# A change to a kernel

A Trainium2 kernel in raw Bass. Each change is traced through the code before it is run; then its result is given, and at the end why.

## The inputs

From the reference program:

~~~python
kernel_name = 'mk_seq_preln_d1_jaxref_r4_f7f46e'
_drawn_inputs = setup_inputs
def setup_inputs(seed: int=0):
    np.random.seed(seed)
    _w = jnp.asarray
    def _L0_attn_setup():
        import jax, jax.numpy as jnp
        import numpy as np
        B, S, D, N = (16, 512, 256, 16)
        key = jax.random.key(seed)
        ks = jax.random.split(key, 8)
        sc = lambda d: 1.0 / np.sqrt(d)
        return {'x': jax.random.normal(ks[0], (B, S, D), jnp.float32), 'WA': jax.random.normal(ks[1], (N, D), jnp.float32) * sc(D), 'WB': jax.random.normal(ks[2], (N, D), jnp.float32) * sc(D), 'WC': jax.random.normal(ks[3], (D, N), jnp.float32) * sc(N), 'WD': jax.random.normal(ks[4], (D, D), jnp.float32) * sc(D), 'bD': jax.random.normal(ks[5], (D,), jnp.float32) * 0.01, 'Wg': jax.random.normal(ks[6], (D, D), jnp.float32) * sc(D), 'bg': jax.random.normal(ks[7], (D,), jnp.float32) * 0.01}
    _L0_attn_in = _L0_attn_setup()
    def _L0_ffn_setup():
        import jax, jax.numpy as jnp
        import numpy as np
        B, S, H = (2, 512, 256)
        E, K, F_EXP, F_SHARED = (16, 2, 128, 256)
        key = jax.random.key(seed)
        ks = jax.random.split(key, 9)
        sc = 1.0 / np.sqrt(H)
        scf = 1.0 / np.sqrt(F_EXP)
        scfs = 1.0 / np.sqrt(F_SHARED)
        return {'x': jax.random.normal(ks[0], (B, S, H), dtype=jnp.float32), 'router_w': jax.random.normal(ks[1], (H, E), dtype=jnp.float32) * sc, 'gate_w': jax.random.normal(ks[2], (E, H, F_EXP), dtype=jnp.float32) * sc, 'up_w': jax.random.normal(ks[3], (E, H, F_EXP), dtype=jnp.float32) * sc, 'down_w': jax.random.normal(ks[4], (E, F_EXP, H), dtype=jnp.float32) * scf, 'shared_gate_w': jax.random.normal(ks[5], (H, F_SHARED), dtype=jnp.float32) * sc, 'shared_up_w': jax.random.normal(ks[6], (H, F_SHARED), dtype=jnp.float32) * sc, 'shared_down_w': jax.random.normal(ks[7], (F_SHARED, H), dtype=jnp.float32) * scfs}
    _L0_ffn_in = _L0_ffn_setup()
    _d = {'L0_attn_x': _L0_attn_in['x'], 'L0_attn_WA': _L0_attn_in['WA'], 'L0_attn_WB': _L0_attn_in['WB'], 'L0_attn_WC': _L0_attn_in['WC'], 'L0_attn_WD': _L0_attn_in['WD'], 'L0_attn_bD': _L0_attn_in['bD'], 'L0_attn_Wg': _L0_attn_in['Wg'], 'L0_attn_bg': _L0_attn_in['bg'], 'L0_ffn_router_w': _L0_ffn_in['router_w'], 'L0_ffn_gate_w': _L0_ffn_in['gate_w'], 'L0_ffn_up_w': _L0_ffn_in['up_w'], 'L0_ffn_down_w': _L0_ffn_in['down_w'], 'L0_ffn_shared_gate_w': _L0_ffn_in['shared_gate_w'], 'L0_ffn_shared_up_w': _L0_ffn_in['shared_up_w'], 'L0_ffn_shared_down_w': _L0_ffn_in['shared_down_w']}
    _x0 = _d['L0_attn_x']
    _d['L0_attn_x'] = jax.random.normal(jax.random.fold_in(jax.random.key(seed), 1), (16, 512, 256), dtype=_x0.dtype)
    del _x0
    return _d
def setup_inputs(seed=0):
    import zlib
    import numpy as np
    out = dict(_drawn_inputs(seed))
    spreads = {}
    factors = {'L0_attn_bD': 7.758, 'L0_attn_bg': 8.0}
    for name, (base, spread) in spreads.items():
        noise = np.random.default_rng([zlib.crc32(name.encode()), seed]).standard_normal(out[name].shape)
        drawn = base * np.exp(spread * noise) if base else spread * noise
        out[name] = jnp.asarray(drawn.astype(out[name].dtype))
    for name, factor in factors.items():
        out[name] = (out[name] * factor).astype(out[name].dtype)
    return out
~~~

## The kernel

This version passes the check below. Parts that the changes do not touch are left out, as marked.

~~~python
from contextlib import ExitStack
import concourse.bass as bass
from concourse import mybir
ALU = mybir.AluOpType
ACT = mybir.ActivationFunctionType
AX_X = mybir.AxisListType.X
F32 = mybir.dt.float32
F32R = mybir.dt.float32r
BF16 = mybir.dt.bfloat16
I32 = mybir.dt.int32
U32 = mybir.dt.uint32
P = 128
EPS = 1e-5
RSQRT_SEED = 1597463007.0
def preln_gated_scan_and_routed_experts(nc, x, wa_t, wb_t, wc_t, wgd_t, bias, router_w, gate_w, up_w, down_w,
                                        shared_gu, shared_down, out):
    B, S, D = x.shape
    N = wa_t.shape[1]
    E = router_w.shape[1]
    F = gate_w.shape[2]
    TOP = 2
    T = B * S
    KC = D // P
    J = S // P
    REGION = T + P
    ROWS = E // 2 * REGION
    HALF = 2 * (-(-(T // P + E - 1) // 8) * 4)
    PAIRS = HALF
    TILES = 2 * PAIRS
    GU = KC * 2 * F
    NOWHERE = 2 ** 30
    W = 16
    SLOTS = 4
    RING = 8
# ... lines 35 to 37 left out
    best_rows = nc.dram_tensor("best_rows", (ROWS, META1), F32, kind="Internal").ap()
    second_rows = nc.dram_tensor("second_rows", (ROWS, ROW - H2), F32, kind="Internal").ap()
    sums = nc.dram_tensor("sums", (ROWS, D), F32, kind="Internal").ap()
    x_blocks = x.rearrange("b (j p) d -> p b j d", p=P)
    out_rows = out.rearrange("b s d -> (b s) d")
    with ExitStack() as ctx:
        def sb(name, shape, dt=F32):
            return ctx.enter_context(nc.sbuf_tensor(name, shape, dt))
        def psum(name, shape, dt=F32):
            return ctx.enter_context(nc.psum_tensor(name, shape, dt))
        def sem(name):
            return ctx.enter_context(nc.semaphore(name))
        ring = sb("ring", [P, SLOTS * J, ROW])
# ... lines 51 to 69 left out
        wd_hi = sb("wd_hi", [P, E, D], F32R)
        part_a = ctx.enter_context(ExitStack())
        def sb_a(name, shape, dt=F32):
            return part_a.enter_context(nc.sbuf_tensor(name, shape, dt))
        raw_w = sb_a("raw_w", [P, E, GU])
        raw_down = sb_a("raw_down", [P, E, D])
# ... lines 76 to 116 left out
        def staged(b, size, at=0):
            return late[:, b * 4 * D + at:b * 4 * D + at + size]
# ... lines 119 to 126 left out
        w_lo = sb("w_lo", [P, E, GU], F32R)
        wd_lo = sb("wd_lo", [P, E, D], F32R)
        w_hi = sb("w_hi", [P, E, GU], F32R)
# ... lines 130 to 155 left out
        raw_down_in = sem("raw_down_in")
        w_hi_ready = sem("w_hi_ready")
        w_lo_ready = sem("w_lo_ready")
        wd_hi_ready = sem("wd_hi_ready")
        wd_lo_ready = sem("wd_lo_ready")
# ... lines 161 to 211 left out
        sent1 = [sem(f"sent1{i}") for i in range(4)]
# ... lines 213 to 233 left out
        NEWTON = 12
        EXPONENT = 2 ** 23
        PASSES = ((0, 0), (0, 1), (1, 0))
        gate_bank, up_bank, shared_out, c_bank = (dn, dn), (cb, gu), (dn, cb), (gu, cb)
        block = ctx.enter_context(nc.Block())
        def wait_apart(eng, semaphore, value):
            eng.wait_ge(semaphore, value)
            eng.nop(nofuse=True)
        def known(s, least):
            return not isinstance(s, int) or s >= least
        def half_steps(eng, half):
            for s in range(-1, 4):
                half(s, s % 4, s // 4)
            with eng.Fori(1, B // 4 - 1) as i:
                for m in range(4):
                    half(4 * i + m, m, i)
            for s in range(B - 4, B + 1):
                half(s, s % 4, s // 4)
        def has_front(s):
            return not isinstance(s, int) or s + 1 < B
        def has_back(s):
            return not isinstance(s, int) or 0 <= s < B
        def gu_bank(p):
            return zv[p][:].rearrange("q (h w) -> q h w", h=2)
        @block.sync
        def _(sp):
            def load_x(b, m, n):
                if known(b, SLOTS):
                    wait_apart(sp, xc_ready, 2 * (b - SLOTS) + 2)
                sp.dma_start(xs[:, J * m:J * m + J, :], x_blocks[:, b, :, :]).then_inc(x_in[m], W)
            def load_expert(e):
                gate_up = raw_w[:, bass.ds(e, 1), :].rearrange("q e (c g f) -> q e c g f", c=KC, g=2)[:, 0]
                sp.dma_start(gate_up[:, :, 0, :], gate_w[e].rearrange("(c q) f -> q c f", q=P)).then_inc(raw_w_in, W)
                sp.dma_start(gate_up[:, :, 1, :], up_w[e].rearrange("(c q) f -> q c f", q=P)).then_inc(raw_w_in, W)
                sp.dma_start(raw_down[:, bass.ds(e, 1), :], down_w[e][:, None, :]).then_inc(raw_down_in, W)
            load_x(0, 0, 0)
            sp.dma_start(raw_wgd.rearrange("q (c n) -> q c n", c=KC), wgd_t.rearrange("(c q) n -> q c n", q=P)).then_inc(
# ... lines 271 to 287 left out
            def fill(rows, at, end, semaphore):
                regions = rows.rearrange("(g r) d -> r g d", r=REGION)
                nowhere = fill_rows[:, None, at:end].to_broadcast([P, E // 2, end - at])
                sp.dma_start(regions[0:P], nowhere).then_inc(semaphore, W)
                sp.dma_start(regions[REGION - P:REGION], nowhere).then_inc(semaphore, W)
# ... lines 293 to 302 left out
            for e in range(B - 4, B):
                load_expert(e)
            fill(sums, 0, D, sums_filled)
            wait_apart(sp, tab_ready, 2)
            for m in range(SLOTS):
                wait_apart(sp, sent0[m], W * J * B // SLOTS)
                wait_apart(sp, sent1[m], W * J * B // SLOTS)
            regs = [sp.alloc_register(f"row_reg{m}") for m in range(8)]
            def starts_of(first):
                sp.load(regs, starts[0:1, bass.ds(first, 8)])
                return [sp.snap(r, min_val=0, max_val=ROWS - P) for r in regs]
            def load_best(q, r, at):
                for h in range(2):
                    sp.dma_start(ring[:, 2 * r + h, 0:META1], best_rows[bass.ds(at[h], P), :]).then_inc(rows_in[r], W)
            def load_second(q, r, at):
                for h in range(2):
                    sp.dma_start(ring[:, 2 * r + h, H2:ROW], second_rows[bass.ds(at[h], P), :]).then_inc(rows_in[r], W)
            def load_sums(q, r, at):
                for h in range(2):
                    sp.dma_start(ring[:, 2 * r + h, 0:D], sums[bass.ds(at[h], P), :]).then_inc(sums_in[r], W)
            for i in range(2):
                at = starts_of(8 * i)
                for m in range(4):
                    load_best(4 * i + m, 4 * i + m, at[2 * m:2 * m + 2])
            with sp.Fori(1, HALF // 16) as i:
                for g in range(2):
                    at = starts_of(16 * i + 8 * g)
                    for m in range(4):
                        wait_apart(sp, by_sent[4 * g + m], 2 * W * i)
                        load_best(8 * i + 4 * g + m, 4 * g + m, at[2 * m:2 * m + 2])
            n = HALF // 16
            for g in range(2):
                at = starts_of(P + 8 * g)
                for m in range(4):
                    wait_apart(sp, by_sent[4 * g + m], 2 * W * n)
                    load_second(8 * n + 4 * g + m, 4 * g + m, at[2 * m:2 * m + 2])
            for g in range(2):
                at = starts_of(P + 8 * g)
# ... lines 341 to 352 left out
        def _(pe):
            def transposes(bank, at, src, sem_, n=1):
                for k, s in enumerate(src):
                    last = pe.transpose(bank[:, at + P * k:at + P * k + P], s, ident[:])
                last.then_inc(sem_, n)
            def three_passes(dst, lhs, rhs, depth=KC):
                steps = [(a, b, c) for a, b in PASSES for c in range(depth)]
                for m, (a, b, c) in enumerate(steps):
                    last = pe.matmul(dst, lhs(a, c), rhs(b, c), start=m == 0, stop=m == len(steps) - 1)
                return last
            def shared_down_of(k, j):
                if j == 0:
                    pe.wait_ge(innerT_ready, 2 * k + 2)
                at = (j % 2) * D
                three_passes(shared_out[j // 2][:, at:at + D], lambda a, c: innerT[a][:, c, j * P:(j + 1) * P],
                             lambda b, c: wshd[b][:, c, :]).then_inc(dn_done, 1)
            def front_transposes(b, g):
                pe.wait_ge(xn_ready, J * b + 2 * g + 2)
                transposes(tr[g], 0, [xn[:, 2 * g + h, c * P:(c + 1) * P] for h in range(2) for c in range(KC)], t1_done)
            def half(s, m, n):
# ... lines 373 to 377 left out
                def gates(g):
                    if g:
                        pe.wait_ge(gate_ready, 2 * f + 1)
                    elif known(f, 1):
                        pe.wait_ge(gate_ready, 2 * f)
                    projected(zv[0], 0, g).then_inc(z_done, 1)
                def less_dx(g):
                    if g:
                        pe.wait_ge(gated_ready, 2 * f + 1)
                    elif known(f, 1):
                        pe.wait_ge(gated_ready, 2 * f)
                    projected(zv[1], D, g)
                def projected(bank, at, g):
                    two = bank[:].rearrange("q (j d) -> q j d", j=2)
                    pe.matmul(two, ones[:], bias_parts[:, None, at:at + D].to_broadcast([P, 2, D]), start=True, stop=False)
                    for h in range(2):
                        rows = slice((2 * g + h) * P, (2 * g + h + 1) * P)
                        for a, b in PASSES:
                            for c in range(KC):
                                end = pe.matmul(two[:, h], xT[a][:, c, rows], wgd[b][:, c, at:at + D], start=False,
                                                stop=at == 0 and h == 1 and (a, b, c) == (1, 0, KC - 1))
                    return end
# ... lines 400 to 415 left out
                def ranks_of(b):
                    pe.wait_ge(chosen_ready, b + 1)
                    ranks = misc[:, 0:J * TOP * E].rearrange("q (j k e) -> q j k e", j=J, k=TOP)
                    pe.matmul(ranks, earlier[:], chosen[:], start=True, stop=False)
                    for j in range(J - 1):
                        pe.matmul(ranks[:, j + 1:J], ones[:], chosen[:, j:j + 1].to_broadcast([P, J - 1 - j, TOP, E]),
                                  start=False, stop=False)
                    for j in range(J):
                        last = pe.matmul(ranks, ones[:], chosen_sum[:, j:j + 1].to_broadcast([P, J, TOP, E]),
                                         start=False, stop=j == J - 1)
                    last.then_inc(rank_done, 1)
                def shared_gate(c):
                    if c:
                        pe.wait_ge(silu_ready, 2 * k + 1)
                    elif known(k, 1):
                        pe.wait_ge(shared_added, 2 * k - 1)
                    three_passes(gate_bank[c][:], lambda a, i: wsh[a][:, i, c * P:(c + 1) * P],
                                 lambda b, i: h2T[b][:, i, :]).then_inc(gate_done, 1)
                def shared_up(c):
                    if front:
                        pe.wait_ge(c_ready, 2 * f + 2 - c)
                    elif c:
                        pe.wait_ge(inner_ready, 2 * k)
                    else:
                        pe.wait_ge(shared_added, 2 * k)
                    three_passes(up_bank[c][:], lambda a, i: wsh[a][:, i, D + c * P:D + (c + 1) * P],
                                 lambda b, i: h2T[b][:, i, :]).then_inc(up_done, 1)
                def back_transposes(g):
                    pe.wait_ge(h2_ready, J * k + 2 * g + 2)
                    if not front:
                        pe.wait_ge(h2T_ready, 2 * k + g - 1)
                    transposes(tr[g], 0, [ring[:, J * m + 2 * g + h, H2 + c * P:H2 + (c + 1) * P]
                                          for h in range(2) for c in range(KC)], t2_done)
# ... lines 449 to 524 left out
            for c in range(4, 8):
                last = pe.matmul(zv[0][:, (c - 4) * P:(c - 3) * P], table_cols[:, c:c + 1].to_broadcast([P, P]), ident[:],
                                 start=True, stop=True)
            last.then_inc(count_done, 1)
            gate_up_w = [w.rearrange("q e w -> q (e w)") for w in (w_hi[:], w_lo[:])]
            down_parts = [w.rearrange("q e d -> q (e d)") for w in (wd_hi[:], wd_lo[:])]
            btr, bgu, bth, bdn = (tr[0], tr[1]), (zv[0], zv[1]), (cb, misc), (gu, dn)
            regs = [pe.alloc_register(f"weight_reg{k}") for k in range(12)]
            def rows_transposed(q, r, n):
                p = r % 2
                pe.wait_ge(rows_in[r], 2 * W * (n + 1))
                if known(q, 2):
                    pe.wait_ge(bx_lo, q - 1)
                transposes(btr[p], 0, [ring[:, 2 * r + h, H2 + c * P:H2 + (c + 1) * P]
                                       for h in range(2) for c in range(KC)], bt_done)
            def gate_up(q, p, at):
                pe.wait_ge(bx_lo, q + 1)
                if known(q, 2):
                    pe.wait_ge(binner, q - 1)
                for h in range(2):
                    last = three_passes(bgu[p][:, h * 2 * F:(h + 1) * 2 * F],
                                        lambda a, c: bx[a][:, p, (h * KC + c) * P:(h * KC + c + 1) * P],
                                        lambda b, c: gate_up_w[b][:, bass.ds(at[h] * 2 + c * 2 * F, 2 * F)])
                last.then_inc(bgu_done, 1)
            def inner_turned(q, p):
                pe.wait_ge(binner, q + 1)
                if known(q, 2):
                    pe.wait_ge(bh_ready, q - 1)
                transposes(bth[p], 0, [b_inner[:, p, h * F:(h + 1) * F] for h in range(2)], bth_done)
            def down(q, p, at):
                pe.wait_ge(bh_ready, q + 1)
                if known(q, 2):
                    pe.wait_ge(by_ready, q - 1)
                for h in range(2):
                    last = three_passes(bdn[p][:, h * D:(h + 1) * D], lambda a, c: b_innerT[a][:, p, h * P:(h + 1) * P],
                                        lambda b, c: down_parts[b][:, bass.ds(at[h], D)], depth=1)
                last.then_inc(bdn_done, 1)
            def eight_pairs(i, last=False):
                for g in range(2):
                    first = isinstance(i, int) and i == 0 and g == 0
# ... lines 565 to 568 left out
                    for m in range(4):
# ... lines 570 to 576 left out
                        if first and m == 0:
                            pe.wait_ge(w_lo_ready, E // 2)
                            pe.wait_ge(wd_lo_ready, E // 4)
                        gate_up(q, m % 2, at[here:here + 2])
                        if known(q, 2):
# ... lines 582 to 593 left out
        def _(act):
            def normalise(dst, src, col, done):
                act.activation(dst, src, ACT.Identity, scale=rstd[:, col:col + 1],
                               bias=shift[:, col:col + 1]).then_inc(done, 1)
            def turned_out(dst, bank, g, done):
                act.activation(dst[:, :, g * 2 * P:(g + 1) * 2 * P].rearrange("q c (h t) -> q h c t", h=2),
                               bank[:].rearrange("q (h c t) -> q h c t", h=2, c=KC), ACT.Copy).then_inc(done, 1)
            def inner_hi(k, c):
                act.wait_ge(inner_ready, 2 * k + c + 1)
                if known(k, 1):
                    act.wait_ge(dn_done, J * k)
                act.activation(innerT[0][:, c, :], act_s[:, c, :], ACT.Copy).then_inc(innerT_hi, 1)
            def half(s, m, n):
                f, k = s + 1, s
# ... lines 608 to 610 left out
                pairs_split = 0
                def expert_hi(count):
                    nonlocal pairs_split
                    if last_back:
                        for e in range(pairs_split, pairs_split + count):
                            act.activation(w_hi[:, 2 * e:2 * e + 2, :], raw_w[:, 2 * e:2 * e + 2, :], ACT.Copy).then_inc(
                                w_hi_ready, 1)
                        pairs_split += count
                def gates_out(g):
                    act.wait_ge(z_done, 2 * f + g + 1)
                    if known(f, 1) or g:
                        act.wait_ge(x1_ready, 2 * f + g)
                    act.activation(gate_t[:], zv[0][:].rearrange("q (j d) -> q j d", j=2), ACT.Tanh,
                                   scale=0.5).then_inc(gate_ready, 1)
                def c_out(g):
                    act.wait_ge(c_done, 2 * f + g + 1)
                    if known(f, 1) or g:
                        act.wait_ge(x1_ready, 2 * f + g)
                    act.activation(x_c[:], c_bank[g][:].rearrange("q (j d) -> q j d", j=2), ACT.Copy).then_inc(c_ready, 1)
                def silu_out(c):
                    act.wait_ge(gate_done, 2 * k + c + 1)
                    if known(k, 1):
                        act.wait_ge(innerT_ready, 2 * k + c - 1)
                    act.activation(act_s[:, c, :], gate_bank[c][:], ACT.Silu).then_inc(silu_ready, 1)
                def h2(j):
                    row = ring[:, J * m + j, :]
                    normalise(row[:, H2:META1], row[:, 0:D], j, h2_ready)
                def states_out(q):
                    act.activation(state_parts[q:q + N, :], states[:], ACT.Copy).then_inc(states_hi, 1)
                def xn_of(j):
                    if xn_next:
                        normalise(xn[:, j, :], xs[:, J * ((m + 2) % 4) + j, :], J + j, xn_ready)
# ... lines 643 to 680 left out
                if back:
                    if known(k, 1):
                        act.wait_ge(up_done, 2 * k)
                    for g in range(2):
                        act.wait_ge(t2_done, 2 * k + g + 1)
                        turned_out(h2T[0], tr[g], g, h2T_hi)
                expert_hi(2)
                if front:
                    c_out(1)
                if back:
                    silu_out(0)
                if xn_next:
                    act.wait_ge(c_done, 2 * f + 2)
                    for g in range(2):
                        act.wait_ge(t1_done, 2 * (s + 2) + g + 1)
                        turned_out(xT[0], tr[g], g, xT_hi)
                if back:
                    act.wait_ge(below_ready, 2 * k + 2)
                    if known(k, 1):
                        act.wait_ge(probs_ready, k)
                    act.activation(under[:], below[:], ACT.Tanh, scale=0.5).then_inc(under_ready, 1)
                    inner_hi(k, 0)
                    silu_out(1)
                expert_hi(4)
            act.wait_ge(attn_w_in, W * 9)
            act.wait_ge(stage_zeroed, 4)
            act.activation(wab[0][:], raw_wab.rearrange("q (c n) -> q c n", c=KC), ACT.Copy).then_inc(attn_hi, 1)
            wgd_in = raw_wgd.rearrange("q (c n) -> q c n", c=KC)
            act.activation(wgd[0][:, :, 0:D], wgd_in[:, :, 0:D], ACT.Copy).then_inc(attn_hi, 1)
            act.activation(wgd[0][:, :, D:2 * D], wgd_in[:, :, D:2 * D], ACT.Copy, scale=-1.0).then_inc(attn_hi, 1)
            act.activation(wc_hi, raw_wc, ACT.Copy).then_inc(attn_hi, 1)
            act.activation(wc_parts[0:64, :], raw_wc[0:64, :], ACT.Copy).then_inc(attn_hi, 1)
            act.activation(state_parts[:], zeros, ACT.Copy).then_inc(attn_hi, 1)
            act.wait_ge(newton, NEWTON)
            act.wait_ge(x_in[0], W)
# ... lines 716 to 721 left out
            act.wait_ge(attn_hi, 6)
            act.wait_ge(attn_lo, 4)
            act.activation(wsh[0][:], raw_wsh.rearrange("q (c n) -> q c n", c=KC), ACT.Copy).then_inc(ffn_hi, 1)
            act.activation(wshd[0][:], raw_wshd.rearrange("q (c n) -> q c n", c=KC), ACT.Copy).then_inc(ffn_hi, 1)
            act.activation(wrt[:, :, 0:E], raw_wrt.rearrange("q (c n) -> q c n", c=KC), ACT.Copy).then_inc(ffn_hi, 1)
            half_steps(act, half)
            act.wait_ge(raw_down_in, W * E)
            for e in range(0, E, 4):
                act.activation(wd_hi[:, e:e + 4, :], raw_down[:, e:e + 4, :], ACT.Copy).then_inc(wd_hi_ready, 1)
            def inner_turned_out(q, p):
                act.wait_ge(bth_done, q + 1)
                if known(q, 2):
                    act.wait_ge(bdn_done, q - 1)
                act.activation(b_innerT[0][:, p, :], (cb, misc)[p][:, 0:2 * F], ACT.Copy).then_inc(bh_hi, 1)
            def pair(q, p, last=False):
                if not last:
                    act.wait_ge(bt_done, q + 2)
                    if known(q, 1):
                        act.wait_ge(bgu_done, q)
                    act.activation(bx[0][:, 1 - p, :], tr[1 - p][:], ACT.Copy).then_inc(bx_hi, 1)
                if known(q, 1):
                    inner_turned_out(q - 1, 1 - p)
# ... lines 744 to 748 left out
            act.wait_ge(bt_done, 1)
            act.activation(bx[0][:, 0, :], tr[0][:], ACT.Copy).then_inc(bx_hi, 1)
            for q in range(4):
                pair(q, q % 2)
# ... lines 753 to 759 left out
        def _(dve):
# ... lines 761 to 766 left out
            def ln1_stats(b, m, n, j):
                if j == 0:
                    dve.wait_ge(x_in[m], W * (n + 1))
                if known(b, 1):
                    wait_apart(dve, ln1_moments, J * b - J + j + 1)
                dve.bn_stats(raw1[:, j, :], xs[:, J * m + j, :]).then_inc(ln1_raw, 1)
            def ln1_means(b, p, j):
                wait_apart(dve, ln1_raw, J * b + j + 1)
                dve.bn_aggr(moments[:, p, J + j, :], raw1[:, j, :]).then_inc(ln1_moments, 1)
# ... lines 776 to 821 left out
            def steps_to_table(s, at, end):
                if isinstance(s, int) and s == B:
                    for m in range(at, end):
                        if m == 0:
                            dve.wait_ge(count_done, 1)
                        else:
                            dve.wait_ge(tab_step, m)
                        table_steps[m]().then_inc(tab_step, 1)
            def turned_rest(dst, bank, g):
                at = slice(g * 2 * P, (g + 1) * 2 * P)
                return dve.tensor_tensor(dst[1][:, :, at].rearrange("q c (h t) -> q h c t", h=2),
                                         bank[:].rearrange("q (h c t) -> q h c t", h=2, c=KC),
                                         dst[0][:, :, at].rearrange("q c (h t) -> q h c t", h=2).bitcast(F32), ALU.subtract)
            def half(s, m, n):
# ... lines 836 to 842 left out
                def y_gated(g):
                    dve.wait_ge(c_done, 2 * f + g + 1)
                    dve.wait_ge(gate_ready, 2 * f + g + 1)
                    dve.scalar_tensor_tensor(gate_t[:], gate_t[:], -1.0, zv[1][:].rearrange("q (j d) -> q j d", j=2),
                                             ALU.add, ALU.mult).then_inc(gated_ready, 1)
                def y_sum(g):
                    dve.wait_ge(gated_ready, 2 * f + g + 1)
                    dve.wait_ge(xc_ready, 2 * f + g + 1)
                    if g == 0 and known(f, SLOTS):
                        dve.wait_ge(sent0[mf], W * J * nf)
                        dve.wait_ge(sent1[mf], W * J * nf)
                    at = J * mf + 2 * g
                    dve.scalar_tensor_tensor(ring[:, at:at + 2, 0:D], gate_t[:], 0.5, x_c[:],
                                             ALU.mult, ALU.add).then_inc(x1_ready, 1)
                def y_stats(j):
                    dve.wait_ge(x1_ready, 2 * f + j // 2 + 1)
                    if known(f, 1):
                        wait_apart(dve, ln2_moments, J * f - J + j + 1)
                    dve.bn_stats(raw2[:, j, :], ring[:, J * mf + j, 0:D]).then_inc(ln2_raw, 1)
                def y_means(j):
                    wait_apart(dve, ln2_raw, J * f + j + 1)
                    dve.bn_aggr(moments[:, 1 - p, j, :], raw2[:, j, :]).then_inc(ln2_moments, 1)
                def gated_inner(b, c):
                    dve.wait_ge(silu_ready, 2 * b + c + 1)
                    dve.wait_ge(up_done, 2 * b + c + 1)
                    dve.tensor_tensor(act_s[:, c, :], up_bank[c][:], act_s[:, c, :], ALU.mult).then_inc(inner_ready, 1)
                def add_shared(g):
                    dve.wait_ge(dn_done, J * (k - 1) + 2 * g + 2)
                    two = ring[:, J * mt + 2 * g:J * mt + 2 * g + 2, 0:D]
                    dve.tensor_tensor(two, two, shared_out[g][:].rearrange("q (j d) -> q j d", j=2),
                                      ALU.add).then_inc(shared_added, 1)
                def stats(j):
                    if stats_next:
                        ln1_stats(s + 3, (m + 3) % 4, n + (m >= 1), j)
                def means(j):
                    if stats_next:
                        ln1_means(s + 3, 1 - p, j)
                def places(b):
                    dve.wait_ge(rank_done, b + 1)
                    dve.tensor_tensor(place[:], misc[:, 0:J * TOP * E].rearrange("q (j k e) -> q j k e", j=J, k=TOP),
                                      direction[:], ALU.mult).then_inc(rank_out, 1)
                def places_from_base(b):
                    dve.wait_ge(rank_out, b + 1)
                    dve.tensor_tensor(place[:], place[:], first_place[:], ALU.add).then_inc(place_ready, 1)
                def count(b):
                    dve.tensor_tensor(chosen_sum[:], chosen_sum[:], chosen[:], ALU.add).then_inc(sum_ready, 1)
                def places_chosen(b):
                    dve.wait_ge(place_ready, b + 1)
                    dve.tensor_tensor(placed[:], chosen[:], place[:], ALU.mult).then_inc(placed_ready, 1)
                def slots(b, r):
                    dve.wait_ge(placed_ready, b + 1)
                    if known(b, 2):
                        dve.wait_ge(sent0[(r + 2) % 4], W * J * ((b - 2) // 4 + 1) if isinstance(b, int)
                                    else W * J * (n + (r == 2)))
                    with nc.allow_low_precision(reason="one integer below 2 ** 24 and zeros"):
                        dve.tensor_reduce(slot0[:, r % 2, :], placed[:, :, 0, :], AX_X, ALU.add).then_inc(slots_ready, 1)
                        dve.tensor_reduce(ring[:, J * r:J * r + J, META0].bitcast(I32), placed[:, :, 1, :], AX_X,
                                          ALU.add).then_inc(slots_ready, 1)
                def odds_reciprocal(b):
                    dve.wait_ge(prob_step, 5 * b + 1)
                    dve.reciprocal(odds[:], odds[:]).then_inc(prob_step, 1)
                def odds_of(b):
                    dve.wait_ge(prob_step, 5 * b + 2)
                    dve.scalar_tensor_tensor(odds[:], under[:], 1.0, odds[:], ALU.add, ALU.mult).then_inc(prob_step, 1)
                def odds_total(b):
                    dve.wait_ge(prob_step, 5 * b + 3)
                    dve.tensor_reduce(odds_sum[:], odds[:, :, 0:E], AX_X, ALU.add).then_inc(prob_step, 1)
                def best_weight(b, r):
                    dve.wait_ge(prob_step, 5 * b + 4)
                    dve.reciprocal(ring[:, J * r:J * r + J, META0 + 1], odds_sum[:]).then_inc(prob_step, 1)
                def next_newton(i):
                    if front:
                        newton_op(s + 3, 1 - p, i)
                def expert_lo(count):
                    nonlocal pairs_split
                    for e in range(pairs_split, pairs_split + count):
                        dve.wait_ge(w_hi_ready, e + 1)
                        dve.tensor_tensor(w_lo[:, 2 * e:2 * e + 2, :], raw_w[:, 2 * e:2 * e + 2, :],
                                          w_hi[:, 2 * e:2 * e + 2, :].bitcast(F32), ALU.subtract).then_inc(w_lo_ready, 1)
                    pairs_split += count
                pairs_split = 0
                if isinstance(s, int) and s == -1:
                    dve.wait_ge(ln1_moments, 2 * J)
                    dve.wait_ge(xn_ready, J)
                    for i in range(NEWTON):
                        newton_op(1, 1, i)
                if back:
# ... lines 930 to 943 left out
                if front:
                    dve.wait_ge(decay_ready, f + 1)
                    dve.tensor_tensor_scan(states[:], states[:], misc[32:32 + N, :], 0.0,
                                           ALU.mult, ALU.add).then_inc(scanned, 1)
                if tail:
                    best_weight(k - 1, mt)
                stats(2)
                stats(3)
                means(0)
                means(1)
                if front:
                    dve.wait_ge(states_hi, 2 * f + 1)
                    dve.tensor_tensor(state_parts[32:32 + N, :], states[:], state_parts[0:N, :].bitcast(F32),
                                      ALU.subtract).then_inc(states_ready, 1)
                means(2)
                means(3)
# ... lines 960 to 970 left out
                if tail:
                    add_shared(0)
                if front:
                    y_sum(0)
                if tail:
                    add_shared(1)
                if back:
                    for g in range(2):
                        dve.wait_ge(h2T_hi, 2 * k + g + 1)
                        turned_rest(h2T, tr[g], g).then_inc(h2T_ready, 1)
                if front:
                    y_stats(0)
                    y_stats(1)
                    y_means(0)
                    y_means(1)
                if front:
                    y_gated(1)
                if last_back:
                    expert_lo(2)
                if back:
                    dve.wait_ge(router_done, k + 1)
                    both = misc[:, 0:J * 2 * E].rearrange("q (j a e) -> q j e a", a=2, e=E)
                    dve.tensor_reduce(logits[:], both, AX_X, ALU.add).then_inc(logits_ready, 1)
                if back:
                    wait_apart(dve, logits_ready, k + 1)
# ... lines 996 to 1006 left out
                if back:
                    if known(k, 1):
                        dve.wait_ge(under_ready, k)
                    dve.tensor_tensor(below[:, :, 0:E], logits[:], best[:, :, 0:1].to_broadcast([P, J, E]),
                                      ALU.subtract).then_inc(below_ready, 1)
                    dve.tensor_tensor(below[:, :, E], best[:, :, 1], best[:, :, 0], ALU.subtract).then_inc(below_ready, 1)
                if front:
                    y_means(2)
# ... lines 1015 to 1024 left out
                        dve.wait_ge(h2_ready, J * k + J)
                    if xn_next:
                        dve.wait_ge(xn_ready, J * (s + 3))
                    if stats_next:
                        dve.wait_ge(ln1_moments, J * (s + 3) + J)
                    dve.wait_ge(ln2_moments, J * f + J)
                next_newton(0)
                next_newton(1)
                if xn_next:
                    dve.wait_ge(xT_hi, 2 * (s + 2) + 1)
                    turned_rest(xT, tr[0], 0).then_inc(xT_ready, 1)
                next_newton(2)
                next_newton(3)
# ... lines 1038 to 1048 left out
                if last_back:
                    places(k)
                    count(k)
                    places_from_base(k)
                    places_chosen(k)
                    slots(k, m)
                    expert_lo(4)
                steps_to_table(s, 0, 22)
            wait_apart(dve, moments_set, 1)
            def first_stats(b):
                for j in range(J):
                    ln1_stats(b, b, 0, j)
                for j in range(J):
                    ln1_means(b, b, j)
# ... lines 1063 to 1070 left out
            def bias_link(ins):
                nonlocal bias_ops
                bias_ops += 1
                ins.then_inc(bias_step, 1)
                dve.wait_ge(bias_step, bias_ops)
# ... lines 1076 to 1085 left out
            dve.tensor_tensor(wab[1][:], raw_wab.rearrange("q (c n) -> q c n", c=KC), wab[0][:].bitcast(F32),
                              ALU.subtract).then_inc(attn_lo, 1)
            wgd_in = raw_wgd.rearrange("q (c n) -> q c n", c=KC)
            dve.tensor_tensor(wgd[1][:, :, 0:D], wgd_in[:, :, 0:D], wgd[0][:, :, 0:D].bitcast(F32),
                              ALU.subtract).then_inc(attn_lo, 1)
            dve.scalar_tensor_tensor(wgd[1][:, :, D:2 * D], wgd_in[:, :, D:2 * D], -1.0, wgd[0][:, :, D:2 * D].bitcast(F32),
                                     ALU.mult, ALU.subtract).then_inc(attn_lo, 1)
            dve.tensor_tensor(wc_parts[64:96, :], raw_wc[64:96, :], wc_hi[64:96, :].bitcast(F32),
                              ALU.subtract).then_inc(attn_lo, 1)
            for g in range(2):
                dve.wait_ge(xT_hi, g + 1)
                turned_rest(xT, tr[g], g).then_inc(xT_ready, 1)
            first_stats(1)
            dve.wait_ge(const_ready, 1)
            half_steps(dve, half)
            dve.wait_ge(count_done, 2)
            rows_of = misc[0:1, :].rearrange("q (a k t) -> q a k t", a=2, k=TOP)
            dve.tensor_copy(starts[:], misc[0:1, 0:TOP * P]).then_inc(tab_ready, 1)
            dve.tensor_copy(weights_at[:].rearrange("q (k t) -> q k t", k=TOP), rows_of[:, 1, :, 0:HALF]).then_inc(tab_ready, 1)
            for e in range(0, E, 4):
                dve.wait_ge(wd_hi_ready, e // 4 + 1)
                dve.tensor_tensor(wd_lo[:, e:e + 4, :], raw_down[:, e:e + 4, :], wd_hi[:, e:e + 4, :].bitcast(F32),
                                  ALU.subtract).then_inc(wd_lo_ready, 1)
            def rows_rest(p):
                dve.tensor_tensor(bx[1][:, p, :], tr[p][:], bx[0][:, p, :].bitcast(F32), ALU.subtract).then_inc(bx_lo, 1)
            def inner_rest(q, p):
                dve.wait_ge(bh_hi, q + 1)
                dve.tensor_tensor(b_innerT[1][:, p, :], (cb, misc)[p][:, 0:2 * F], b_innerT[0][:, p, :].bitcast(F32),
                                  ALU.subtract).then_inc(bh_ready, 1)
            def results_out(q, r, n, second):
                dve.wait_ge(bdn_done, q + 1)
                if known(n, 1):
                    dve.wait_ge(by_sent[r], 2 * W * n)
                if second:
                    dve.wait_ge(sums_in[r], 2 * W * (n - HALF // 16 + 1))
                at = (META1 if second else META0) + 1
                for h in range(2):
                    row = ring[:, 2 * r + h, :]
                    ins = dve.scalar_tensor_tensor(y[:, r, h, :], (gu, dn)[r % 2][:, h * D:(h + 1) * D], row[:, at:at + 1],
                                                   row[:, 0:D], ALU.mult, ALU.add)
                ins.then_inc(by_ready, 1)
            def pair(q, r, n, second, last=False):
                p = r % 2
                if not last:
# ... lines 1130 to 1138 left out
                if known(q, 2):
                    results_out(q - 2, (r + 6) % 8, n if r >= 2 else n - 1, second)
            dve.wait_ge(w_lo_ready, E // 2)
            dve.wait_ge(count_done, 3)
            dve.tensor_scalar(repeated[:], zv[0][:, TOP * P:2 * TOP * P], tile_no[:], None, ALU.mult).then_inc(repeat_step, 1)
# ... lines 1144 to 1166 left out
        def _(pool):
            steps = 0
            def link(ins):
                nonlocal steps
                steps += 1
                ins.then_inc(const_step, 1)
                wait_apart(pool, const_step, steps)
# ... lines 1174 to 1204 left out
            for (hi, lo), raw in ((wsh, raw_wsh), (wshd, raw_wshd)):
                pool.tensor_tensor(lo[:], raw.rearrange("q (c n) -> q c n", c=KC), hi[:].bitcast(F32),
                                   ALU.subtract).then_inc(ffn_lo, 1)
            pool.tensor_tensor(wrt[:, :, E:2 * E], raw_wrt.rearrange("q (c n) -> q c n", c=KC), wrt[:, :, 0:E].bitcast(F32),
                               ALU.subtract).then_inc(ffn_lo, 1)
            def half(s, m, n):
                f, k = s + 1, s
                mf, mt = (m + 1) % 4, (m + 3) % 4
                front, back, tail = has_front(s), has_back(s), known(s, 1)
                def x_plus_c(g):
                    wait_apart(pool, c_ready, 2 * f + g + 1)
                    pool.tensor_tensor(x_c[:], xs[:, J * mf + 2 * g:J * mf + 2 * g + 2, :], x_c[:],
                                       ALU.add).then_inc(xc_ready, 1)
                def inner_lo(b, c):
                    wait_apart(pool, innerT_hi, 2 * b + c + 1)
                    pool.tensor_tensor(innerT[1][:, c, :], act_s[:, c, :], innerT[0][:, c, :].bitcast(F32),
                                       ALU.subtract).then_inc(innerT_ready, 1)
                def send_second(j):
                    pool.indirect_dma_start(
                        out=second_rows, out_offset=bass.IndirectOffsetOnAxis(
                            ap=ring[:, J * mt + j, META0:META0 + 1].bitcast(I32), axis=0),
                        in_=ring[:, J * mt + j, H2:ROW], in_offset=None).then_inc(sent1[mt], W)
                def send_best(j):
                    pool.indirect_dma_start(
                        out=best_rows, out_offset=bass.IndirectOffsetOnAxis(ap=slot0[:, mt % 2, j:j + 1], axis=0),
                        in_=ring[:, J * mt + j, 0:META1], in_offset=None).then_inc(sent0[mt], W)
                def second_weight(b, r):
                    wait_apart(pool, prob_step, 5 * b + 5)
                    pool.tensor_tensor(ring[:, J * r:J * r + J, META1 + 1], odds[:, :, E],
                                       ring[:, J * r:J * r + J, META0 + 1], ALU.mult).then_inc(probs_ready, 1)
# ... lines 1235 to 1239 left out
                if tail:
                    wait_apart(pool, slots_ready, 2 * k)
                    wait_apart(pool, probs_ready, k)
                    wait_apart(pool, id_ready, k)
                    wait_apart(pool, h2_ready, J * k)
                    if isinstance(s, int) and s == 1:
                        wait_apart(pool, filled, 4 * W)
                    for j in range(J):
                        send_second(j)
                if front:
                    x_plus_c(1)
                if tail:
                    wait_apart(pool, shared_added, 2 * k - 1)
                    send_best(0)
                    send_best(1)
                    wait_apart(pool, shared_added, 2 * k)
                    send_best(2)
                    send_best(3)
                if back:
                    if known(k, SLOTS):
                        wait_apart(pool, sent1[m], W * J * n)
                    if known(k, 1):
                        wait_apart(pool, result_row_ready, k)
                    pool.tensor_copy(ring[:, J * m:J * m + J, META1].bitcast(I32), result_row[:]).then_inc(id_ready, 1)
                    wait_apart(pool, id_ready, k + 1)
# ... lines 1265 to 1271 left out
            def targets(q, r, n, at, second):
                wait_apart(pool, rows_in[r], 2 * W * (n + 1))
                if known(n, 1):
                    wait_apart(pool, by_sent[r], 2 * W * n)
                pool.tensor_tensor(target[:, r, :], ring[:, 2 * r:2 * r + 2, META1 if second else META0].bitcast(I32),
                                   repeats[:, int(second), bass.ds(at, 2)], ALU.add).then_inc(target_ready, 1)
            def send_pair(q, r, second):
                wait_apart(pool, target_ready, q + 1)
                wait_apart(pool, by_ready, q + 1)
                rows, size = (out_rows, T) if second else (sums, ROWS)
                for h in range(2):
                    pool.indirect_dma_start(
                        out=rows, out_offset=bass.IndirectOffsetOnAxis(ap=target[:, r, h:h + 1], axis=0),
                        in_=y[:, r, h, :], in_offset=None, bounds_check=size - 1,
                        oob_is_err=False).then_inc(by_sent[r], W)
            wait_apart(pool, repeat_step, 3)
            def eight_pairs(i, first, second):
                for r in range(8):
                    for ahead in range(r + (r > 0), min(r + 2, 8)):
                        targets(8 * i + ahead, ahead, i, 16 * (i - first) + 2 * ahead, second)
                    send_pair(8 * i + r, r, second)
# ... lines 1293 to 1298 left out
def kernel(**inputs):
# ... lines 1300 to 1320 left out
    for name, v in laid.items():
        v = _np.ascontiguousarray(v)
        arrays[f"in_{name}"] = v
        args.append(nc.dram_tensor(f"in_{name}", v.shape, _mybir.dt.from_np(v.dtype), kind="ExternalInput").ap())
    args.append(nc.dram_tensor("out_0", laid["x"].shape, _mybir.dt.float32, kind="ExternalOutput").ap())
# ... lines 1326 to 1329 left out
~~~

## The check

Each version is built for the chip and then run in the instruction-level simulator with its race detector on. The run must end, and the outputs must be finite and agree with the reference within bounds. A version can fail by a data race, a semaphore race, a deadlock, NaN or inf, wrong values, a read of memory that it has not written, or a refusal by the build. The simulator fills memory that was never written with NaN and refuses most reads of bytes that still belong to an earlier tile.

## Change 1, to the kernel above

~~~diff
--- before.py
+++ after.py
@@ -306,7 +306,6 @@
             wait_apart(sp, tab_ready, 2)
             for m in range(SLOTS):
                 wait_apart(sp, sent0[m], W * J * B // SLOTS)
-                wait_apart(sp, sent1[m], W * J * B // SLOTS)
             regs = [sp.alloc_register(f"row_reg{m}") for m in range(8)]
             def starts_of(first):
                 sp.load(regs, starts[0:1, bass.ds(first, 8)])
@@ -331,6 +330,8 @@
                         wait_apart(sp, by_sent[4 * g + m], 2 * W * i)
                         load_best(8 * i + 4 * g + m, 4 * g + m, at[2 * m:2 * m + 2])
             n = HALF // 16
+            for m in range(SLOTS):
+                wait_apart(sp, sent1[m], W * J * B // SLOTS)
             for g in range(2):
                 at = starts_of(P + 8 * g)
                 for m in range(4):
@@ -616,6 +617,12 @@
                             act.activation(w_hi[:, 2 * e:2 * e + 2, :], raw_w[:, 2 * e:2 * e + 2, :], ACT.Copy).then_inc(
                                 w_hi_ready, 1)
                         pairs_split += count
+                def down_hi():
+                    if isinstance(s, int) and B - 3 <= s < B - 1:
+                        if s == B - 3:
+                            act.wait_ge(raw_down_in, W * E)
+                        for e in range((s - B + 3) * E // 2, (s - B + 4) * E // 2, 4):
+                            act.activation(wd_hi[:, e:e + 4, :], raw_down[:, e:e + 4, :], ACT.Copy).then_inc(wd_hi_ready, 1)
                 def gates_out(g):
                     act.wait_ge(z_done, 2 * f + g + 1)
                     if known(f, 1) or g:
@@ -684,9 +691,10 @@
                     for g in range(2):
                         act.wait_ge(t2_done, 2 * k + g + 1)
                         turned_out(h2T[0], tr[g], g, h2T_hi)
-                expert_hi(2)
+                expert_hi(4)
                 if front:
                     c_out(1)
+                down_hi()
                 if back:
                     silu_out(0)
                 if xn_next:
@@ -701,7 +709,7 @@
                     act.activation(under[:], below[:], ACT.Tanh, scale=0.5).then_inc(under_ready, 1)
                     inner_hi(k, 0)
                     silu_out(1)
-                expert_hi(4)
+                expert_hi(2)
             act.wait_ge(attn_w_in, W * 9)
             act.wait_ge(stage_zeroed, 4)
             act.activation(wab[0][:], raw_wab.rearrange("q (c n) -> q c n", c=KC), ACT.Copy).then_inc(attn_hi, 1)
@@ -725,9 +733,6 @@
             act.activation(wshd[0][:], raw_wshd.rearrange("q (c n) -> q c n", c=KC), ACT.Copy).then_inc(ffn_hi, 1)
             act.activation(wrt[:, :, 0:E], raw_wrt.rearrange("q (c n) -> q c n", c=KC), ACT.Copy).then_inc(ffn_hi, 1)
             half_steps(act, half)
-            act.wait_ge(raw_down_in, W * E)
-            for e in range(0, E, 4):
-                act.activation(wd_hi[:, e:e + 4, :], raw_down[:, e:e + 4, :], ACT.Copy).then_inc(wd_hi_ready, 1)
             def inner_turned_out(q, p):
                 act.wait_ge(bth_done, q + 1)
                 if known(q, 2):
@@ -920,6 +925,12 @@
                         dve.tensor_tensor(w_lo[:, 2 * e:2 * e + 2, :], raw_w[:, 2 * e:2 * e + 2, :],
                                           w_hi[:, 2 * e:2 * e + 2, :].bitcast(F32), ALU.subtract).then_inc(w_lo_ready, 1)
                     pairs_split += count
+                def down_lo():
+                    if isinstance(s, int) and B - 3 <= s < B - 1:
+                        for e in range((s - B + 3) * E // 2, (s - B + 4) * E // 2, 4):
+                            dve.wait_ge(wd_hi_ready, e // 4 + 1)
+                            dve.tensor_tensor(wd_lo[:, e:e + 4, :], raw_down[:, e:e + 4, :], wd_hi[:, e:e + 4, :].bitcast(F32),
+                                              ALU.subtract).then_inc(wd_lo_ready, 1)
                 pairs_split = 0
                 if isinstance(s, int) and s == -1:
                     dve.wait_ge(ln1_moments, 2 * J)
@@ -947,6 +958,7 @@
                                            ALU.mult, ALU.add).then_inc(scanned, 1)
                 if tail:
                     best_weight(k - 1, mt)
+                steps_to_table(s, 0, 18)
                 stats(2)
                 stats(3)
                 means(0)
@@ -974,6 +986,8 @@
                     y_sum(0)
                 if tail:
                     add_shared(1)
+                if last_back:
+                    expert_lo(1)
                 if back:
                     for g in range(2):
                         dve.wait_ge(h2T_hi, 2 * k + g + 1)
@@ -986,7 +1000,7 @@
                 if front:
                     y_gated(1)
                 if last_back:
-                    expert_lo(2)
+                    expert_lo(1)
                 if back:
                     dve.wait_ge(router_done, k + 1)
                     both = misc[:, 0:J * 2 * E].rearrange("q (j a e) -> q j e a", a=2, e=E)
@@ -1028,6 +1042,9 @@
                     if stats_next:
                         dve.wait_ge(ln1_moments, J * (s + 3) + J)
                     dve.wait_ge(ln2_moments, J * f + J)
+                down_lo()
+                if last_back:
+                    expert_lo(1)
                 next_newton(0)
                 next_newton(1)
                 if xn_next:
@@ -1052,8 +1069,9 @@
                     places_from_base(k)
                     places_chosen(k)
                     slots(k, m)
-                    expert_lo(4)
-                steps_to_table(s, 0, 22)
+                    expert_lo(2)
+                if last:
+                    steps_to_table(s, 18, 22)
             wait_apart(dve, moments_set, 1)
             def first_stats(b):
                 for j in range(J):
@@ -1102,10 +1120,9 @@
             rows_of = misc[0:1, :].rearrange("q (a k t) -> q a k t", a=2, k=TOP)
             dve.tensor_copy(starts[:], misc[0:1, 0:TOP * P]).then_inc(tab_ready, 1)
             dve.tensor_copy(weights_at[:].rearrange("q (k t) -> q k t", k=TOP), rows_of[:, 1, :, 0:HALF]).then_inc(tab_ready, 1)
-            for e in range(0, E, 4):
-                dve.wait_ge(wd_hi_ready, e // 4 + 1)
-                dve.tensor_tensor(wd_lo[:, e:e + 4, :], raw_down[:, e:e + 4, :], wd_hi[:, e:e + 4, :].bitcast(F32),
-                                  ALU.subtract).then_inc(wd_lo_ready, 1)
+            dve.wait_ge(w_hi_ready, E // 2)
+            dve.tensor_tensor(w_lo[:, E - 2:E, :], raw_w[:, E - 2:E, :], w_hi[:, E - 2:E, :].bitcast(F32),
+                              ALU.subtract).then_inc(w_lo_ready, 1)
             def rows_rest(p):
                 dve.tensor_tensor(bx[1][:, p, :], tr[p][:], bx[0][:, p, :].bitcast(F32), ALU.subtract).then_inc(bx_lo, 1)
             def inner_rest(q, p):
@@ -1211,6 +1228,7 @@
                 f, k = s + 1, s
                 mf, mt = (m + 1) % 4, (m + 3) % 4
                 front, back, tail = has_front(s), has_back(s), known(s, 1)
+                last = isinstance(s, int) and s == B
                 def x_plus_c(g):
                     wait_apart(pool, c_ready, 2 * f + g + 1)
                     pool.tensor_tensor(x_c[:], xs[:, J * mf + 2 * g:J * mf + 2 * g + 2, :], x_c[:],
@@ -1244,7 +1262,7 @@
                     wait_apart(pool, h2_ready, J * k)
                     if isinstance(s, int) and s == 1:
                         wait_apart(pool, filled, 4 * W)
-                    for j in range(J):
+                    for j in range(2 if last else J):
                         send_second(j)
                 if front:
                     x_plus_c(1)
@@ -1255,6 +1273,9 @@
                     wait_apart(pool, shared_added, 2 * k)
                     send_best(2)
                     send_best(3)
+                if last:
+                    send_second(2)
+                    send_second(3)
                 if back:
                     if known(k, SLOTS):
                         wait_apart(pool, sent1[m], W * J * n)
~~~

### Trace

1. Hunks in order.
 - SP: the four `sent1[m]` waits move from ahead of the best-row loads to ahead of the second-row loads (ring, `best_rows`, `second_rows`).
 - ACT: new `down_hi` (`wd_hi`, `raw_down_in`, `wd_hi_ready`) in halves 13 and 14.
 - ACT: `expert_hi(2)` and `expert_hi(4)` exchange sizes (`w_hi`, `w_hi_ready`).
 - ACT: the `wd_hi` loop after `half_steps` goes.
 - DVE: new `down_lo` (`wd_lo`, `wd_lo_ready`).
 - DVE: `steps_to_table(s, 0, 18)` moves up, with 18 to 22 at the end under `if last:` (`tab_step`, `count_done`).
 - DVE: `expert_lo` is split 1, 1, 1, 2 with one pair after `half_steps` (`w_lo`, `w_lo_ready`).
 - DVE: the `wd_lo` loop after `half_steps` goes.
 - Pool: a new name `last`; in the last half, `send_second(2)` and `(3)` follow the `send_best` calls (ring, `sent0`, `sent1`).

2. Constants: B=16, J=4, E=16, T=8192, ROWS=8·8320=66560, HALF=2·(10·4)=80. Each `sent0[m]` and `sent1[m]` ends at W·J·B/SLOTS = 16·4·16/4 = 256. The moved wait therefore asks for a value that is still reached: four batches per slot, four DMAs each, 16 per DMA. The moved `send_second` calls keep the total at four per batch, so no wait becomes unreachable through the count.

3. Does the moved `sent1` wait protect only `second_rows`? The DRAM side is fine: `load_second` first runs after the new waits, while `load_best` reads `best_rows`, which `sent0` covers. The ring is the other side. `send_second(j)` reads `in_=ring[:, J * mt + j, H2:ROW]` and its offsets at `META0`. `load_best` writes `ring[:, 2 * r + h, 0:META1]`. ACT's `normalise(row[:, H2:META1], row[:, 0:D], ...)` shows that `H2:META1` is the normalised row, D columns wide, so `0:META1` contains it. The two ranges share `H2:META1`, and the load also covers `META0`.

4. Rows by number. The first loads, `for i in range(2)`, use r = 0 to 7, hence ring rows 0 to 15: all SLOTS·J = 16 rows. In the last half s=16, m=0, so mt=(0+3)%4=3 and k-1=15. The sends read rows 12 to 15. Loads r=6 write rows 12 and 13; loads r=7 write rows 14 and 15. Every row of the last sends is overwritten.

5. What does SP still wait for before those loads? `tab_ready` at 2, then `sent0[0..3]` at 256. `tab_ready` comes from two DVE copies after `count_done` reaches 2, out of `misc`. That chain is the ranks, the counts and the table steps; its printed lines contain no `sent1` wait. `sent0[3]` at 256 says only that the best-row DMAs of rows 12 to 15 landed.

6. Could Pool order imply it? In the last half the order is `send_second(0)`, `send_second(1)`, `send_best(0..3)`, then `send_second(2)`, `send_second(3)`. The last two are issued after every DMA that `sent0[3]` counts. When `sent0[3]` is 256 they need not even have been issued, so they may read rows 14 and 15 after `load_best` has replaced the bytes. For the earlier pair, issue order gives no completion: the Trainium skill's page "DMA: Bandwidth & Descriptors" states that DMAs through the same engine are not ordered and that the completion semaphore is the ordering a kernel has. The loads are on SP's queue as well, a different one.

7. Do other `sent1` waits close it? Pool's `wait_apart(pool, sent1[m], W * J * n)` covers a slot's reuse: at k=12 to 15 it proves batches 8 to 11. DVE's `y_sum` waits `sent1[mf]` likewise for f at most 15, again four batches back. Batches 12 to 15 have only the SP wait that was moved. So slots 0 to 2 lose their ordering too, with batches 12, 13 and 14, and slot 3 with batch 15. The new wait stands after all best-row loads: first eight and the `Fori` ones. `by_sent` in that loop comes from `send_pair`, which runs after the first loads, so it cannot precede them. This is a write against an unfinished read of the ring.

8. Weight splits. Printed ACT calls still total 6 of 8 pairs; the remaining pairs lie in left-out lines 643 to 680. Printed DVE calls are 1+1+1+2 plus the explicit pair 7 (`E - 2:E`), 6 as before (2+4), with the rest left out. `w_lo_ready` at E//2 = 8 stays consistent with the earlier total.

9. `down_hi`: s=13 gives e=0,4; s=14 gives e=8,12. That is four increments, matching `wd_lo_ready` at E//4. `raw_down_in` at W·E = 256 needs `load_expert` for all 16; SP issues the last ones for `range(B - 4, B)`, before the fill of `sums`. What paces those loads is left out (lines 293 to 302). `down_lo` waits `wd_hi_ready` at e//4+1 = 1 to 4, and ACT's copies stand ahead of its `silu_out(0)` in the same half. Each `wd_lo` slice reads a `wd_hi` slice already waited for.

10. Can the early `expert_lo(1)` lock with ACT? At s=15, `front` is false and `back_transposes(g)` waits `h2T_ready` at 2k+g-1, that is 29 and 30. Both come from earlier batches, so it does not need DVE's current `turned_rest`. ACT reaches `expert_hi(4)` directly after its two `turned_out` calls. No cycle appears in printed lines.

11. Table steps 0 to 17 wait on `count_done` 1 before DVE's `add_shared`. PE's first count is among left-out lines 449 to 524, so a cycle there cannot be decided. The name `last` in DVE's `half` is not added by the diff; lines 836 to 842, where it may be defined, are left out. That remains an unseen risk of a refused build.

12. Weighing: steps 3 to 7 give an overlap on printed lines alone, with no remaining semaphore between the last `send_second` reads of ring columns `H2:META1` and the SP `load_best` writes. The unordered pair exists on every schedule, and the reordered sends 2 and 3 make the overlap in time likely. The doubts in step 11 rest on unseen lines and rank below it. The forecast is a data race reported on `ring`.

Verdict before the run: it fails with a data race (chance of passing: 6 in 100).

### Result

The version failed with a data race.

~~~text
RaceCondition: Single-core race (core 0)
WRITE(ring) without proper synchronization with prior op READ(ring) that updates sent13 to 240, but this WRITE only waited on sent13 >= 224. The current op is SDMA packets on HWDGE queue of SP (qSPDynamicHW) engines 0,1,2,3,4,5,6,7,8,9,10,11,12,13,14,15 (#96 on engine 0).
Prior Instruction I-10038 :  PL DMACopy out=[dt.float32@second_rows_set:[[260, 66560], [1, 260]]] in=[dt.float32@ring_set+7540:[[8320, 128], [1, 260]], dt.int32@ring_set+7536:[[8320, 128], [1, 1]], R[Pool_last_index_10036]] queue=qPoolDynamic mode=Copy oob_is_err=True cce_op=AluOpType.bypass single_packet=False ant_dge_precooked=False  update:S[sent13]+=16
Current Instruction I-381 :  SP DMACopy out=[dt.float32@ring_set+7280:[[8320, 128], [1, 516]], R64[SP_bcreg0_lo:SP_bcreg0_hi]] in=[dt.float32@best_rows_set:R[SP_tmp_379][[516, 128], [1, 516]], R64[SP_bcreg0_lo:SP_bcreg0_hi]] queue=qSPDynamicHW mode=Copy oob_is_err=True cce_op=AluOpType.bypass single_packet=False ant_dge_precooked=True  update:S[rows_in7]+=16
~~~

## Trying a fix

Step 6 found it: the READ of `ring` that takes `sent13` to 240 is the last half's `send_second(2)`, row 14, columns from 260. The WRITE at +7280 is `load_best` with r=7, ordered only after 224; it needs `sent1[3]` at 256.

~~~diff
--- before.py
+++ after.py
@@ -323,4 +323,6 @@
                 at = starts_of(8 * i)
                 for m in range(4):
+                    if 4 * i + m == 7:
+                        wait_apart(sp, sent1[3], W * J * B // SLOTS)
                     load_best(4 * i + m, 4 * i + m, at[2 * m:2 * m + 2])
             with sp.Fori(1, HALF // 16) as i:
~~~

Only sends 2 and 3 of batch 15 follow the counted `send_best` DMAs; both read rows 14 and 15, which r=7 overwrites. Sends ahead in the same queue have their reads ordered by `sent0`. The value 256 is reached without SP, so no deadlock arises. The remaining risk is a hidden later fault, likeliest in the last `w_lo` pair, which now reads `raw_w` after `half_steps`. Chance of passing: 85 in 100.

The patched version passed the check.

The passing run confirms that `sent1[3]` at 256 before r=7 is enough for the checker; it was not run on a chip. The patch cures the fault. It gives up the overlap of r=7 with the last two sends. The forecast's "both read rows 14 and 15" is loose: send 2 reads row 14, send 3 row 15. Its `raw_w` risk was a guess at left-out lines. Putting all four `send_second` calls first again would be another place.

## Why change 1 failed

The rule is that a DMA's full count shows that the DMAs ahead of it in the same rings have finished reading, as the Trainium skill's DMA page has it. It shows nothing of a DMA queued after it: here, with no drain between, the read of that one is covered by its own full count, or by the full count of a DMA queued behind it in the same rings. Before the change, all `send_second` calls preceded the `send_best` calls, and SP waited for every `sent1[m]` besides. On a chip, `second_rows` could receive replaced bytes, or a send could use a replaced offset.

The trace in hindsight. The forecast was right. Steps 3, 4 and 6 decided it: overlapping columns, rows 14 and 15, and sends issued after everything that `sent0[3]` counts.

Step 6 misapplies the page in "For the earlier pair, issue order gives no completion": this hazard concerns reads, and a later completion shows that an earlier descriptor on the same engine's queue has finished reading. The message's 224 agrees, since it covers sends 0 and 1.

Step 7 is false in "slots 0 to 2 lose their ordering too": their `send_second` calls precede the last `send_best` calls that `sent0` counts, so those reads are covered. The patched version, which has no early `sent1` wait for those slots, passed. Step 5 is false in "says only" for the same reason: `sent0[3]` at 256 also shows that sends 0 and 1 have finished reading.

Steps 8, 9 and 11 rested partly on left-out lines; the patched version keeps that code, and its pass settles the doubts about `last` and the table steps under this check.

To carry over. When DMAs that read a buffer are moved to after the DMAs whose semaphore a later overwriter on a different queue waits for, and no drain or barrier stands between, check that the overwriter also waits, before it writes those rows, for the moved DMAs' own full count or for that of a DMA queued behind them in the same rings.
